# A change to a kernel

A Trainium2 kernel in raw Bass. Each change is traced through the code before it is run; then its result is given, and at the end why.

## The inputs

The reference program's inputs, by name, type and shape:

~~~text
L0_attn_x: float32 [8, 1024, 256]
L0_attn_conv1_w: float32 [1024, 1, 5]
L0_attn_conv1_b: float32 [1024]
L0_attn_conv2_w: float32 [256, 4, 5]
L0_attn_conv2_b: float32 [256]
L0_attn_ln0_g: float32 [256]
L0_attn_ln0_b: float32 [256]
L0_attn_Wq: float32 [4, 256, 256]
L0_attn_bq: float32 [4, 256]
L0_attn_Wk: float32 [4, 256, 256]
L0_attn_bk: float32 [4, 256]
L0_attn_Wv: float32 [4, 256, 256]
L0_attn_bv: float32 [4, 256]
L0_attn_lnA_g: float32 [4, 256]
L0_attn_lnA_b: float32 [4, 256]
L0_attn_W1: float32 [256, 1024]
L0_attn_b1: float32 [1024]
L0_attn_W2: float32 [1024, 256]
L0_attn_b2: float32 [256]
L0_attn_ln2_g: float32 [256]
L0_attn_ln2_b: float32 [256]
L0_ffn_fc1_A: float32 [64, 256, 64]
L0_ffn_fc1_B: float32 [64, 64, 1024]
L0_ffn_fc2_A: float32 [64, 1024, 64]
L0_ffn_fc2_B: float32 [64, 64, 256]
L0_ffn_fc1_logits: float32 [64]
L0_ffn_fc2_logits: float32 [64]
~~~

## The kernel

This version passes the check below. Parts that the changes do not touch are left out, as marked.

~~~python
import concourse.bass as bass
from concourse import mybir
from contextlib import ExitStack
F32 = mybir.dt.float32
F32R = mybir.dt.float32r
U32 = mybir.dt.uint32
I32 = mybir.dt.int32
ALU = mybir.AluOpType
ACT = mybir.ActivationFunctionType
P = 128
ENGINES = ("tensor", "vector", "scalar", "gpsimd", "sync")
class Stage:
    def __init__(self, nc, ctx, label):
        self.nc, self.ctx, self.label = nc, ctx, label
        self.queue = {e: [] for e in ENGINES}
# ... lines 16 to 18 left out
    def do(self, engine, make, done=None, after=(), dma=None, apart=False):
        if done is not None:
            if engine not in self.sem:
                self.sem[engine] = self.ctx.enter_context(self.nc.semaphore(f"{self.label}_{engine}"))
                self.count[engine] = 0
            self.count[engine] += 1
            assert done not in self.event, done
            self.event[done] = (engine, self.count[engine])
        if dma is not None:
            if dma not in self.dma_sem:
                tag = "_".join(str(x) for x in dma) if isinstance(dma, tuple) else dma
                self.dma_sem[dma] = self.ctx.enter_context(self.nc.semaphore(f"{self.label}_dma_{tag}"))
                self.dma_count[dma] = 0
                self.dma_engine[dma] = engine
            self.dma_count[dma] += 1
        apart = apart or engine in ("gpsimd", "sync")
        if apart and engine not in self.relay:
            self.relay[engine] = self.ctx.enter_context(self.nc.semaphore(f"{self.label}_relay_{engine}"))
        self.queue[engine].append((make, done, after, dma, apart))
# ... lines 38 to 41 left out
        engine, k = self.event[name]
        n = self.count[engine]
        return self.sem[engine], n, n * (1 - back) + k
    def credit(self, engine, eng):
        if engine in self.sem:
            eng.sem_inc(self.sem[engine], self.count[engine])
        for name, count in self.dma_count.items():
            if self.dma_engine[name] == engine:
                eng.sem_inc(self.dma_sem[name], 16 * count)
    def emit(self, engine, eng, iteration, where_is=None, ops=None):
        seen = {}
        for make, done, after, dma, apart in (self.queue[engine] if ops is None else ops):
            waited = False
            for item in after:
                if isinstance(item, At):
                    stage, name, where, back = item.stage, item.name, item.iteration, 0
                    if isinstance(where, str):
                        where = where_is[where]
                elif isinstance(item, LastUse):
                    stage, name, where, back = item.stage, item.banks.last[item.bank], where_is[item.iteration], 0
                elif isinstance(item, BankFree):
                    stage, name, where, back = self, item.banks.last[item.bank], iteration, 1
                elif isinstance(item, Prev):
                    stage, name, where, back = self, item.name, iteration, 1
                else:
                    stage, name, where, back = self, item, iteration, 0
                sem, per, const = stage.value(name, where, back)
                spot = (stage.label, id(sem), id(where))
                if seen.get(spot, -1) >= const:
                    continue
                seen[spot] = const
                eng.wait_ge(sem, where * per + const)
                waited = True
                if engine == "sync" and not isinstance(iteration, int):
                    eng.sem_inc(self.relay[engine], 1)
                    waited = False
            if waited and apart and not isinstance(iteration, int):
                eng.sem_inc(self.relay[engine], 1)
            inst = make(eng)
            if done is not None:
                inst.then_inc(self.sem[engine], 1)
            if dma is not None:
                inst.then_inc(self.dma_sem[dma], 16)
class Prev:
    def __init__(self, name):
        self.name = name
class At:
    def __init__(self, stage, name, iteration):
        self.stage, self.name, self.iteration = stage, name, iteration
class Banks:
    def __init__(self, tensors):
        self.tensors, self.turn, self.last = tensors, 0, {}
    def take(self, reader):
        b = self.turn % len(self.tensors)
        self.turn += 1
        free = self.last.get(b, None)
        self.last[b] = reader
        return self.tensors[b], (free if free is not None else BankFree(self, b))
class BankFree:
    def __init__(self, banks, bank):
        self.banks, self.bank = banks, bank
class LastUse:
    def __init__(self, stage, banks, bank, iteration):
        self.stage, self.banks, self.bank, self.iteration = stage, banks, bank, iteration
def mm(out, lhsT, rhs, start=True, stop=True):
    return lambda e: e.matmul(out, lhsT, rhs, start=start, stop=stop)
def mm3(parts):
    def make(e):
        for out, (wh, wl), (xh, xl), start, stop in parts:
            e.matmul(out, wh, xh, start=start, stop=False)
            e.matmul(out, wh, xl, start=False, stop=False)
# ... lines 113 to 119 stand in the diff
    MT = G // P
    CP = H // 32
    TILES = MT * S
    LANES = 2
    HB = 4
    xg = x.rearrange("b (g s) c -> b g s c", s=S)
    ctx = ExitStack()
    with ctx:
        sb = lambda n, s, d=F32: ctx.enter_context(nc.sbuf_tensor(n, s, d))
        pb = lambda n, s: ctx.enter_context(nc.psum_tensor(n, s, F32))
        band1 = sb("band1", [P, CP * HB * P])
        band1_hi = sb("band1_hi", [P, CP * HB, P], F32R)
        band1_lo = sb("band1_lo", [P, CP * HB, P], F32R)
        band2 = sb("band2", [P, CP * HB, 3, 32])
        bias1 = sb("bias1", [P, CP * HB])
        bias2 = sb("bias2", [P, CP])
        gain = sb("gain0", [P, H])
        shift = sb("shift0", [P, H])
        identity = sb("identityA", [P, P])
# ... lines 139 to 143 left out
        hidden = sb("hidden", [P, 2, HB, G + 2])
        convT = sb("convT", [P, 2, G])
        y = [sb(f"yA{l}", [P, TILES, H]) for l in range(LANES)]
        h = [sb(f"hA{l}", [P, TILES, H]) for l in range(LANES)]
        stats = sb("statsA", [P, LANES, TILES, 6])
        moments = sb("momentsA", [P, LANES, TILES, 2])
        var_eps = sb("var_epsA", [P, LANES, TILES])
        rstd = sb("rstdA", [P, LANES, TILES])
        xt_ps = [pb(f"xt_ps{i}", [P, 2, G]) for i in range(2)]
        hid_ps = [pb(f"hid_ps{i}", [P, 2, G]) for i in range(3)]
        conv_ps = pb("conv_ps", [P, 512])
        back_ps = [pb(f"back_ps{i}", [P, MT, P]) for i in range(2)]
        setup = Stage(nc, ctx, "convset")
        work = Stage(nc, ctx, "conv")
        tail = Stage(nc, ctx, "convtail")
        PARTS = 4
# ... lines 160 to 169 stand in the diff
        b1f = lambda t: t[:, :, :].rearrange("p b n -> p (b n)")
        for k in range(PARTS):
            cols = slice(k * width, (k + 1) * width)
            setup.do("vector", lambda e, c=cols: e.tensor_copy(b1f(band1_hi)[:, c], band1[:, c]), done=("hi", k),
                     after=[("band1", k)])
            setup.do("vector", lambda e, c=cols: e.tensor_tensor(
# ... lines 176 to 183 left out
        def load(l, reg):
# ... lines 185 to 187 left out
            def copy(p0, p1, mt, w0, w1, s0, g0):
                def make(e):
                    src = xg[bass.ds(b(e), 1), g0:g0 + p1 - p0, s0:s0 + w1 - w0, :]
# ... lines 191 to 209 left out
        def earlier(kind, n, ring):
            return [(kind, n - ring)] if n >= ring else [Prev((kind, n - ring + n_steps))]
        def to_channels(n):
# ... lines 213 to 228 left out
            flat = lambda t: t[:, :, :].rearrange("p a g -> p (a g)")
# ... lines 230 to 235 left out
        def conv1(n):
            l, cp = steps[n]
            r = n % 2
            for cg in range(2):
# ... lines 240 to 248 left out
                for j in range(2):
                    blk = 2 * cg + j
                    work.do("scalar", lambda e, j=j, blk=blk, bank=bank: e.activation(
# ... lines 252 to 254 left out
                        after=[("hid", k), At(setup, "bias1", 0)] + earlier("conv", n, 2))
        def conv2(n):
            l, cp = steps[n]
            r = n % 2
            for d in range(3):
                for blk in range(HB):
# ... lines 261 to 267 stand in the diff
        def to_tokens(n):
            l, cp = steps[n]
            r = n % 2
            bank = back_ps[r]
            for mt in range(MT):
                work.do("tensor", lambda e, mt=mt: e.transpose(bank[:, mt, :], convT[:, r, mt * P:(mt + 1) * P],
# ... lines 274 to 286 left out
        def finish(l):
            stage = (work, tail)[l]
            last = ("y", (l + 1) * CP - 1)
            return layernorm_pieces(
                stage, l, [y[l][:, t, :] for t in range(TILES)], [h[l][:, t, :] for t in range(TILES)],
                stats[:, l], moments[:, l], var_eps[:, l], rstd[:, l], minus_half, 1e-12, gain[:, :], shift[:, :],
                ready=[At(work, last, "same iteration") if l else last], free=[Prev(("h0", l))], done=("ln", l),
                first=[At(setup, "small", 0), At(setup, "half", 0)], step=TILES // 2)
        for l in range(LANES):
            def store(e, l=l):
                b = reg[e] * LANES + l
# ... lines 298 to 303 stand in the diff
        marks = []
        for n in range(n_steps + 3):
            if n < n_steps:
# ... lines 307 to 320 left out
        for piece in pieces:
            before = {e: len(tail.queue[e]) for e in ENGINES if e != "sync"}
            piece()
            parts.append({e: tail.queue[e][before[e]:] for e in before})
        (store_0,), (store_1,) = work.queue["sync"], tail.queue["sync"]
        loads = []
        for l in range(LANES):
# ... lines 328 to 333 stand in the diff
                def put(eng, stage, i, ops):
                    reg[eng] = i
                    stage.emit(name, eng, i, {"iteration before": i - 1, "same iteration": i}, ops)
                def steps(eng, i, first=False):
                    at = 0
                    for mark, part in zip(marks, parts):
                        put(eng, work, i, work.queue[name][at:mark[name]])
# ... lines 341 to 346 stand in the diff
                        put(eng, work, 0, loads[l])
                    put(eng, work, 1, loads[0])
                    put(eng, work, 0, [store_0])
                    put(eng, work, 1, loads[1])
                    with eng.Fori(1, trips - 1) as i:
                        put(eng, tail, i - 1, [store_1])
                        put(eng, work, i + 1, loads[0])
                        put(eng, work, i, [store_0])
                        put(eng, work, i + 1, loads[1])
                    put(eng, tail, trips - 2, [store_1])
                    put(eng, work, trips - 1, [store_0])
                    put(eng, tail, trips - 1, [store_1])
                    for stage, l in ((work, 0), (tail, 1)):
# ... lines 360 to 368 stand in the diff
                    steps(eng, 0, first=True)
                    with eng.Fori(1, trips) as i:
                        steps(eng, i)
                    for part in parts:
                        put(eng, tail, trips - 1, part[name])
# ... lines 374 to 376 left out
def attention_phase(nc, h_in, h_out, T, H, wqkv, rows, bq, bk, rope, tables):
    B = h_in.shape[0]
    L = wqkv.shape[0] - 1
    TILES = T // P
    DUOS = TILES // 2
    CB = H // P
    NH = 16
    HD = H // NH
    HB = P // HD
    LANES = 2
    TQ = 512
    QH = T // TQ
    BV, GAIN, SHIFT = range(3)
    ROWS = 3
    HT = TILES // QH
    ctx = ExitStack()
    with ctx:
        sb = lambda n, s, d=F32: ctx.enter_context(nc.sbuf_tensor(n, s, d))
        pb = lambda n, s: ctx.enter_context(nc.psum_tensor(n, s, F32))
# ... lines 396 to 402 left out
        cos_k = sb("cos_k", [P, TILES, H])
        sin_k = sb("sin_k", [P, TILES, H])
        cos_q = sb("cos_q", [P, CB, T])
        sin_q = sb("sin_q", [P, CB, T])
        identity = sb("identityB", [P, P])
# ... lines 408 to 410 left out
        ones = sb("onesB", [P, P])
# ... lines 412 to 427 left out
        G = sb("G", [P, CB, H + 1])
# ... lines 429 to 438 left out
        stats = sb("statsB", [P, TILES, 6])
        moments = sb("momentsB", [P, TILES, 2])
        var_eps = sb("var_epsB", [P, TILES])
        rstd = sb("rstdB", [P, TILES])
        banks = Banks([pb(f"bank{i}", [P, 512]) for i in range(5)])
        g_ps = [pb(f"g_ps{i}", [P, 512]) for i in range(CB)]
        m_ps = pb("m_ps", [P, 512])
        setup = Stage(nc, ctx, "attset")
        pair = Stage(nc, ctx, "attpair")
        lay = Stage(nc, ctx, "att")
        k_bank = {}
        reg = {}
        two = lambda a: a.unsqueeze(1).broadcast_to([P, 2, a.shape[-1]])
        w3 = wqkv.rearrange("l p (c n) -> l p c n", c=CB)
        for dst, src in ((identity, tables["eye"]), (bqs, bq), (bks, bk)):
            setup.do("scalar", lambda e, d=dst, s=src: e.dma_start(d[:, :], s), dma="first")
        setup.do("scalar", lambda e: e.dma_start(w_raw[:, :, :], w3[0, :, :, 0:2 * H]), dma="w0")
        for name, dst, src in (("cos_k", cos_k, rope["cos_k"]), ("sin_k", sin_k, rope["sin_k"]),
                               ("cos_q", cos_q, rope["cos_q"]), ("sin_q", sin_q, rope["sin_q"])):
            setup.do("scalar", lambda e, d=dst, s=src: e.dma_start(d[:, :, :].rearrange("p a b -> p (a b)"), s), dma=name)
        for dst, src in ((rot, tables["rot"]), (kv_mask, tables["kv_mask"]), (head_mask, tables["head_mask"])):
# ... lines 460 to 474 left out
        def row(which, at=0, n=H):
# ... lines 476 to 484 left out
        def split_h(s, half, stage=None, blocks=range(CB)):
# ... lines 486 to 509 left out
        def project(s, half, which, col, bias, dst, used, sums=None, small=()):
# ... lines 511 to 528 left out
        def keys(s, half, small=()):
# ... lines 530 to 562 left out
        def gram(s, u, small=()):
# ... lines 564 to 638 left out
        def outputs(s, u, small=(), adder="gpsimd"):
# ... lines 640 to 656 left out
        def moments_of(s, half):
            sl = slice(HT * half, HT * (half + 1))
            for t in range(HT * half, HT * (half + 1)):
                lay.do("vector", lambda e, t=t: e.bn_stats(stats[:, t, :], y[:, t, :]), done=("stats", s, t),
                       after=[("y", s, t // 2)])
            for t in range(HT * half, HT * (half + 1)):
                lay.do("vector", lambda e, t=t: e.bn_aggr(moments[:, t, :], stats[:, t, :]), done=("mom", s, t),
                       after=[("stats", s, t)], apart=True)
            lay.do("vector", lambda e: e.tensor_scalar(var_eps[:, sl], moments[:, sl, 1], 1e-12, None, ALU.add),
                   done=("var", s, half), after=[("mom", s, HT * (half + 1) - 1)])
            lay.do("gpsimd", lambda e: e.tensor_tensor(rstd[:, sl], var_eps[:, sl], minus_half[:, 0:HT], ALU.pow),
                   done=("rstd", s, half), after=[("var", s, half), At(setup, "half", 0)])
# ... lines 669 to 677 left out
        def finish_on_vector(s, half):
            tiles = range(HT * half, HT * (half + 1))
            for t in tiles:
                lay.do("vector", lambda e, t=t: e.scalar_tensor_tensor(
                    y[:, t, :], y[:, t, :], moments[:, t, 0:1], row(GAIN)(e), ALU.subtract, ALU.mult),
                    done=("centred", s, t), after=[("mom", s, t)])
            for t in tiles:
                lay.do("vector", lambda e, t=t: e.scalar_tensor_tensor(
                    h[s][:, t, 0:H], y[:, t, :], rstd[:, t:t + 1], row(SHIFT)(e), ALU.mult, ALU.add),
                    done=("ln", s, half) if t == tiles[-1] else ("ln_part", s, t),
                    after=[("rstd", s, half), ("centred", s, t), ("G", s, DUOS - 1)])
# ... lines 689 to 734 left out
        small = denominators(0)
# ... lines 736 to 766 left out
        small = denominators(1)
        outputs(0, 3, small, adder="vector")
        between(small, len(small))
        turned_kv(1)
        split_h(0, 0, blocks=range(1, CB))
        moments_of(0, 1)
# ... lines 773 to 792 stand in the diff
                    where = {"pair": i, "last layer": i * L + (L - 1), "layer before": i * L - 1}
                    reg[eng] = (i, layer)
                    pair.emit(name, eng, i, where, ops)
                def layers(eng, i):
                    if lay.queue[name]:
# ... lines 798 to 800 left out
                def transfers(eng):
# ... lines 802 to 813 left out
                    for s in range(LANES):
                        sem, per, const = pair.value(("sent", s), 0)
                        eng.wait_ge(sem, (B // LANES - 1) * per + const)
                def program(eng):
# ... lines 818 to 823 left out
                    else:
                        with eng.Fori(0, B // LANES) as i:
                            emit_pair(eng, i, pair.queue[name])
                            layers(eng, i)
# ... lines 828 to 834 stand in the diff
    LANES = 2
    TOK = T // LANES
    TILES = TOK // P
    GEL = 5
    B2, GAIN, SHIFT = range(3)
    ctx = ExitStack()
    with ctx:
        sb = lambda n, s, d=F32: ctx.enter_context(nc.sbuf_tensor(n, s, d))
        split = lambda n, s: (sb(n + "_hi", s, F32R), sb(n + "_lo", s, F32R))
# ... lines 844 to 878 stand in the diff
            setup.do("sync", lambda e, src=src, w=w_in: e.dma_start(w, src), dma=("w", n))
# ... lines 880 to 885 stand in the diff
        h_rows = h_in.rearrange("b p (m f) -> b m p f", m=LANES)
        x_rows = x.rearrange("b (m p s) c -> b m p (s c)", m=LANES, p=P)
        o_rows = out.rearrange("b (m p s) c -> b m p (s c)", m=LANES, p=P)
        pick = lambda e, a, s: a[bass.ds(reg[e], 1), s].rearrange("a p f -> (a p) f")
        now = lambda name: At(ahead, name, "this batch")
        before = lambda name: At(work, name, "batch before")
# ... lines 892 to 898 left out
        def transposes(k, s):
            src = (hs, x1)[k][s]
# ... lines 901 to 1014 left out
        with nc.Block() as block:
            def body(name):
                def batch(eng, i, last=False):
                    reg[eng] = i
                    work.emit(name, eng, i, {"this batch": i}, work.queue[name][:mark[name]])
                    if not last:
                        reg[eng] = i + 1
                        ahead.emit(name, eng, i + 1, {"batch before": i})
# ... lines 1023 to 1032 stand in the diff
                        batch(eng, i)
                    batch(eng, B - 1, last=True)
                    if name == "sync":
                        for s in range(LANES):
                            sem, per, const = work.value(("out_sent", s), 0)
                            eng.wait_ge(sem, (B - 1) * per + const)
# ... lines 1039 to 1072 stand in the diff
        AT = (sb("AT_hi", [P, 2, 1024], F32R), sb("AT_lo", [P, 2, 1024], F32R))
# ... lines 1074 to 1118 stand in the diff
            A_d, B_d = comp[bases[f][0]], comp[bases[f][1]]
            d_in, d_out = A_d.shape[1], B_d.shape[2]
            MB = d_in // P
            NW = min(512, d_out)
            WA = min(512, d_in)
            A_BANKS = d_in // WA
# ... lines 1125 to 1127 left out
            def chosen_number(e, f, q, half):
                if (e, q, half) not in number:
                    number[e, q, half] = e.value_load(picks[0:1, bass.ds(reg[e] * 4 + (f * K + 2 * q + half), 1)],
                                                      min_val=0, max_val=N - 1)
                return number[e, q, half]
            def load_pair(f, q, stage, a_rows, B_d, MB, d_out):
                for half in range(2):
# ... lines 1135 to 1146 stand in the diff
                             after=[ready, free], apart=True)
                    stage.do("vector", lambda e: e.scalar_tensor_tensor(lo, src, weight(e), hi.bitcast(F32),
                                                                        ALU.mult, ALU.subtract), done=done_lo, after=[done_hi])
                else:
                    stage.do("scalar", lambda e: e.activation(hi, src, ACT.Copy), done=done_hi, after=[ready, free])
                    stage.do("vector", lambda e: e.tensor_tensor(lo, src, hi.bitcast(F32), ALU.subtract), done=done_lo,
                             after=[done_hi])
            def prepare(f, q, stage, MB, WA, A_BANKS, d_out, small_a, work):
                weight = lambda e: w_col[:, f, bass.ds(reg[e] * 2 + q, 1)]
                multiplied = Prev(("mm", 1)) if q else At(work, ("mm", 0), "before")
                for m in range(MB):
                    at = m * P
# ... lines 1159 to 1172 stand in the diff
                    for n in range(d_out // NW):
                        at = m * d_out + n * NW
                        parts.append((acc[at // 512][:, at % 512:at % 512 + NW],
# ... lines 1176 to 1189 left out
        for f, (hi, lo) in enumerate((up, down)):
            for i in range(4):
                cols = slice(i * 512, (i + 1) * 512)
                fl = lambda t: t[:, :, :].rearrange("p a b -> p (a b)")[:, cols]
                last = At(stages[f][0][1], ("mm", 1), K // 4 - 1)
# ... lines 1195 to 1200 left out
        def wait_for(eng, stage, name, iteration=0):
            sem, per, const = stage.value(name, iteration)
            eng.wait_ge(sem, iteration * per + const)
        with nc.Block() as block:
            def body(name):
                def group(eng, f, i, last=False):
                    (ahead, work), mark, _ = stages[f]
                    emit = lambda ops: (number.clear(), work.emit(name, eng, i, {"this": i}, ops))
                    reg[eng] = i
                    emit(work.queue[name][:mark[name]])
                    if not last:
                        reg[eng] = i + 1
                        number.clear()
                        ahead.emit(name, eng, i + 1, {"before": i})
# ... lines 1215 to 1222 stand in the diff
                        work.credit(name, eng)
# ... lines 1224 to 1249 stand in the diff
                        post[f].emit(name, eng, 0)
                return program
            for name in ENGINES:
                getattr_block(block, name)(body(name))
def layernorm_pieces(stage, key, ins, outs, stats, moments, var_eps, rstd, minus_half, eps, gain, shift,
# ... lines 1255 to 1290 left out
    steps = (measure, centre, apply) if gain is not None else (measure, apply)
    return [lambda f=f, a=a: f(a, min(a + step, n)) for f in steps for a in range(0, n, step)]
def fixed(operand, e):
    return operand(e) if callable(operand) else operand
def getattr_block(block, name):
# ... lines 1296 to 1306 stand in the diff
    x = f("x")
    H = x.shape[2]
    c1, c2 = f("conv1_w"), f("conv2_w")
    d = {"x": x}
    w1 = c1.reshape(H // 16, 2, 8, 4, 5)
    b1 = np.zeros((8, 2, 8, H // 16, 2, 4, 8, 4), c1.dtype)
# ... lines 1313 to 1318 left out
    w2 = c2.reshape(H // 8, 8, 4, 5)
# ... lines 1320 to 1328 left out
    bias1 = f("conv1_b").reshape(H // 8, 32).T
    d["bias1"] = np.ascontiguousarray(np.tile(bias1, (4, 1)))
    bias2 = f("conv2_b").reshape(H // 32, 4, 1, 8)
# ... lines 1332 to 1334 left out
    L, T = w.shape[0], x.shape[1]
# ... lines 1336 to 1340 left out
    inv = (np.float32(1) / np.float32(10000) ** (np.arange(0, H, 2, dtype=np.float32) / np.float32(H))).astype(np.float32)
# ... lines 1342 to 1345 left out
    rows = lambda a: np.ascontiguousarray(order(a).reshape(T // 128, 128, H).transpose(1, 0, 2).reshape(128, -1))
    cols = lambda a: np.ascontiguousarray(order(a).reshape(T, H).T.reshape(2, 128, T).transpose(1, 0, 2).reshape(128, -1))
# ... lines 1348 to 1362 left out
    logits = np.stack([g("fc1_logits"), g("fc2_logits")])
    d["logits"], d["logit_col"] = logits.reshape(1, -1), np.ascontiguousarray(logits.T)
    n = np.arange(64, dtype=np.float32)
    d["index"] = np.concatenate([n[:, None], np.tile(n[None, :32], (64, 1))], axis=1)
# ... lines 1367 to 1379 left out
    shape = inputs["L0_attn_x"].shape
    t["out"] = nc.dram_tensor("out_0", shape, _mybir.dt.float32, kind="ExternalOutput").ap()
    rows = (shape[0], 128, shape[1] * shape[2] // 128)
    t["h0"] = nc.dram_tensor("h0", rows, _mybir.dt.float32, kind="Internal").ap()
    t["h4"] = nc.dram_tensor("h4", rows, _mybir.dt.float32, kind="Internal").ap()
# ... lines 1385 to 1387 left out
~~~

## The check

Each version is built for the chip and then run in the instruction-level simulator with its race detector on. The run must end, and the outputs must be finite and agree with the reference within bounds. A version can fail by a data race, a semaphore race, a deadlock, NaN or inf, wrong values, a read of memory that it has not written, or a refusal by the build. The simulator fills memory that was never written with NaN and refuses most reads of bytes that still belong to an earlier tile.

## Change 1, to the kernel above

~~~diff
--- before.py
+++ after.py
@@ -113,7 +113,7 @@
             last = e.matmul(out, wl, xh, start=False, stop=stop)
         return last
     return make
-def conv_phase(nc, x, bands1, bands2, conv1_b, conv2_b, ln0, eye, h0):
+def conv_phase(nc, x, bands1, bands2, conv1_b, conv2_b, ln0, eye, h0, comp, tri, w_col, picks):
     B, N, H = x.shape
     S, W, TAPS_AHEAD = 4, 8, 2
     G = N // S
@@ -160,10 +160,14 @@
         width = CP * HB * P // PARTS
         setup.do("scalar", lambda e: e.dma_start(identity[:, :], eye), dma="identity")
         setup.do("scalar", lambda e: e.dma_start(bias1[:, :], conv1_b), dma="bias1")
-        for k in range(PARTS):
-            cols = slice(k * width, (k + 1) * width)
-            setup.do("scalar", lambda e, c=cols: e.dma_start(band1[:, c], bands1[:, c]), dma=("band1", k))
-        setup.do("scalar", lambda e: e.dma_start(band2[:, :, :, :].rearrange("p b d n -> p (b d n)"), bands2), dma="small")
+        half2 = CP * HB * 3 * 32 // 2
+        flat2 = band2[:, :, :, :].rearrange("p b d n -> p (b d n)")
+        for dst, src, n, k in ((band1, bands1, width, 0), (flat2, bands2, half2, 0), (band1, bands1, width, 1),
+                               (flat2, bands2, half2, 1), (band1, bands1, width, 2), (band1, bands1, width, 3)):
+            cols = slice(k * n, (k + 1) * n)
+            setup.do("scalar", lambda e, d=dst, s=src, c=cols: e.dma_start(d[:, c], s[:, c]),
+                     dma=("band1" if src is bands1 else "band2", k),
+                     after=[At(work, ("x", 0), 0)] if (dst is flat2 or k) else [])
         setup.do("scalar", lambda e: e.dma_start(bias2[:, :], conv2_b), dma="small")
         setup.do("scalar", lambda e: e.dma_start(gain[:, :], ln0[0:1, :].partition_broadcast(P)), dma="small")
         setup.do("scalar", lambda e: e.dma_start(shift[:, :], ln0[1:2, :].partition_broadcast(P)), dma="small")
@@ -261,7 +265,7 @@
                     work.do("tensor", mm(conv_ps[32 * blk:32 * blk + 32, 0:G], band2[:, 4 * cp + blk, d, :],
                                          hidden[:, r, blk, d:d + G], d == 0, d == 2),
                             done=("conv", n) if d == 2 and blk == HB - 1 else None,
-                            after=[("hidden", 2 * n + 1), At(setup, "small", 0), At(setup, "pad2", 0), At(setup, "pad3", 0)] + earlier("convT", n, 1))
+                            after=[("hidden", 2 * n + 1), At(setup, ("band2", 2 * cp // CP), 0), At(setup, "pad2", 0), At(setup, "pad3", 0)] + earlier("convT", n, 1))
             work.do("vector", lambda e: e.tensor_scalar(convT[:, r, :], conv_ps[:, 0:G], bias2[:, cp:cp + 1], None,
                                                         ALU.add),
                     done=("convT", n), after=[("conv", n), At(setup, "small", 0)] + earlier("back", n, 2))
@@ -298,6 +302,8 @@
                 return e.dma_start(h0[bass.ds(b, 1), :, :].rearrange("a p f -> (a p) f"),
                                    h[l][:, :, :].rearrange("p t c -> p (t c)"))
             (work, tail)[l].do("sync", store, dma=("h0", l), after=[("ln", l)])
+        ranks = rank_stage(nc, ctx, comp, tri, w_col, picks, back_ps[0][:, :, :].rearrange("p a b -> p (a b)"),
+                           back_ps[1][:, :, :].rearrange("p a b -> p (a b)"))
         reg = {}
         pieces = finish(0)
         pieces.insert(4, lambda: None)
@@ -328,6 +334,10 @@
             work.queue["sync"] = []
             load(l, reg)
             loads.append(work.queue["sync"])
+        splits = setup.queue["vector"]
+        band_splits = []
+        for k in range(1, PARTS):
+            band_splits += [splits[2 * k:2 * k + 2], []]
         trips = B // LANES
         with nc.Block() as block:
             def body(name):
@@ -341,6 +351,8 @@
                         at = mark[name]
                         if not first:
                             put(eng, tail, i - 1, part[name])
+                        elif name == "vector":
+                            put(eng, setup, 0, band_splits.pop(0) if band_splits else [])
                     put(eng, work, i, work.queue[name][at:])
                 def transfers(eng):
                     for l in range(LANES):
@@ -360,9 +372,13 @@
                         sem, per, const = stage.value(("h0", l), 0)
                         eng.wait_ge(sem, (trips - 1) * per + const)
                 def program(eng):
-                    for stage in (setup, work, tail):
+                    for stage in (setup, work, tail, ranks):
                         stage.credit(name, eng)
-                    setup.emit(name, eng, 0)
+                    early = {"vector": 2, "scalar": 3}.get(name, len(setup.queue[name]))
+                    put(eng, setup, 0, setup.queue[name][:early])
+                    put(eng, ranks, 0, ranks.queue[name])
+                    if name == "scalar":
+                        put(eng, setup, 0, setup.queue[name][early:])
                     if name == "sync":
                         transfers(eng)
                         return
@@ -773,20 +789,21 @@
         finish_on_vector(0, 1)
         outputs(1, 0)
         outputs(1, 1)
-        moments_of(1, 0)
         outputs(1, 2, adder="vector")
         outputs(1, 3, adder="vector")
         split_h(0, 1)
+        moments_of(1, 0)
+        moments_of(1, 1)
         normalise(1, 0)
+        finish_on_vector(1, 1)
         affine(1, 0)
-        moments_of(1, 1)
-        finish_on_vector(1, 1)
         for half in range(QH):
             split_h(0, half, pair)
         for s in range(LANES):
             def store(e, s=s):
                 return e.dma_start(batch(e, h_out, s), h[s][:, :, 0:H])
-            pair.do("sync", store, dma=("sent", s), after=[At(lay, ("ln", s, 1), "last layer")])
+            pair.do("sync", store, dma=("sent", s), after=[
+                At(lay, ("ln", s, half), "last layer") for half in range(QH)])
         with nc.Block() as block:
             def body(name):
                 def emit_pair(eng, i, ops, layer=None):
@@ -828,7 +845,7 @@
                 return program
             for name in ENGINES:
                 getattr_block(block, name)(body(name))
-def ffn_phase(nc, x, h_in, out, w1, b1, w2, rows2, comp, eye, tri):
+def ffn_phase(nc, x, h_in, out, w1, b1, w2, rows2, comp, eye, w_col, picks):
     B, T, H = x.shape
     F = w1.shape[1] // (H // P)
     CB, FB = H // P, F // P
@@ -844,35 +861,18 @@
         up = [split("up0", [P, CB, F]), split("up1", [P, CB, F])]
         down = [split("down0", [P, FB, H]), split("down1", [P, FB, H])]
         identity = sb("identityC", [P, P])
-        compose_phase(nc, up[1], down[1], comp, identity, eye, tri)
-        pb = lambda n, s: ctx.enter_context(nc.psum_tensor(n, s, F32))
         b1s = sb("b1s", [P, FB])
         vec = sb("vecC", [P, 3 * H])
         minus_half = sb("minus_halfC", [P, TILES])
-        hs = [sb(f"hC{s}", [P, TILES, H]) for s in range(LANES)]
         x_both = sb("xC", [P, LANES, TILES, H])
-        xs = [x_both[:, s, :, :] for s in range(LANES)]
-        y = [sb(f"yC{s}", [P, TILES, H]) for s in range(LANES)]
-        x1 = [sb(f"x1{s}", [P, TILES, H]) for s in range(LANES)]
-        aT = [split(f"aT{s}", [P, CB, TOK]) for s in range(LANES)]
-        act = [split(f"act{s}", [P, FB, TOK]) for s in range(LANES)]
         gel = sb("gel", [P, GEL, TOK])
         zero = sb("zeroC", [P, 512], F32R)
-        stats = sb("statsC", [P, LANES, TILES, 6])
-        moments = sb("momentsC", [P, LANES, TILES, 2])
-        var_eps = sb("var_epsC", [P, LANES, TILES])
-        rstd = sb("rstdC", [P, LANES, TILES])
-        turn = [pb(f"turn{i}", [P, TOK]) for i in range(CB)]
-        banks = Banks([pb(f"bankC{i}", [P, 512]) for i in range(6)])
         setup = Stage(nc, ctx, "ffnset")
-        ahead = Stage(nc, ctx, "ffnahead")
-        work = Stage(nc, ctx, "ffn")
-        reg = {}
+        flat = lambda t: t[:, :, :].rearrange("p a b -> p (a b)")
         setup.do("scalar", lambda e: e.dma_start(b1s[:, :], b1), dma="consts")
         setup.do("scalar", lambda e: e.dma_start(vec[:, :], rows2.partition_broadcast(P)), dma="consts")
         setup.do("gpsimd", lambda e: e.memset(minus_half[:, :], -0.5), done="half")
         setup.do("gpsimd", lambda e: e.memset(zero[:, :].bitcast(F32), 0.0), done="zero")
-        flat = lambda t: t[:, :, :].rearrange("p a b -> p (a b)")
         for n, (src, (hi, lo)) in enumerate(((w1, up[0]), (w2, down[0]))):
             w_in = (gel[:, :, :].rearrange("p a b -> p (a b)"), x_both[:, :, :, :].rearrange("p s a b -> p (s a b)"))[n]
             w_in = w_in[:, 0:src.shape[1]]
@@ -880,6 +880,23 @@
             setup.do("scalar", lambda e, d=flat(hi), w=w_in: e.activation(d, w, ACT.Copy), done=("w_hi", n), after=[("w", n)])
             setup.do("vector", lambda e, d=flat(lo), g=flat(hi), w=w_in: e.tensor_tensor(d, w, g.bitcast(F32), ALU.subtract),
                      done=("w_lo", n), after=[("w_hi", n)])
+        compose_phase(nc, up[1], down[1], comp, identity, eye, w_col, picks, setup)
+        pb = lambda n, s: ctx.enter_context(nc.psum_tensor(n, s, F32))
+        hs = [sb(f"hC{s}", [P, TILES, H]) for s in range(LANES)]
+        xs = [x_both[:, s, :, :] for s in range(LANES)]
+        y = [sb(f"yC{s}", [P, TILES, H]) for s in range(LANES)]
+        x1 = [sb(f"x1{s}", [P, TILES, H]) for s in range(LANES)]
+        aT = [split(f"aT{s}", [P, CB, TOK]) for s in range(LANES)]
+        act = [split(f"act{s}", [P, FB, TOK]) for s in range(LANES)]
+        stats = sb("statsC", [P, LANES, TILES, 6])
+        moments = sb("momentsC", [P, LANES, TILES, 2])
+        var_eps = sb("var_epsC", [P, LANES, TILES])
+        rstd = sb("rstdC", [P, LANES, TILES])
+        turn = [pb(f"turn{i}", [P, TOK]) for i in range(CB)]
+        banks = Banks([pb(f"bankC{i}", [P, 512]) for i in range(6)])
+        ahead = Stage(nc, ctx, "ffnahead")
+        work = Stage(nc, ctx, "ffn")
+        reg = {}
         weights = [At(setup, ("w_lo", 1), 0)]
         consts = [At(setup, "consts", 0), At(setup, "half", 0)]
         vrow = lambda k: vec[:, k * H:(k + 1) * H]
@@ -1023,10 +1040,8 @@
                         reg[eng] = i
                     work.emit(name, eng, i, {"this batch": i}, work.queue[name][mark[name]:])
                 def program(eng):
-                    setup.credit(name, eng)
                     ahead.credit(name, eng)
                     work.credit(name, eng)
-                    setup.emit(name, eng, 0)
                     reg[eng] = 0
                     ahead.emit(name, eng, 0, {"batch before": -1})
                     with eng.Fori(0, B - 1) as i:
@@ -1039,34 +1054,74 @@
                 return program
             for name in ENGINES:
                 getattr_block(block, name)(body(name))
-def compose_phase(nc, up, down, comp, identity, eye, tri):
-    logits, bases, R = comp["logits"], (("A1", "B1"), ("A2", "B2")), 64
-    N = 64
-    K = 32
+def rank_stage(nc, ctx, comp, tri, w_col, picks, rows_ps, picks_ps):
+    logits = comp["logits"]
+    N = logits.shape[1] // 2
+    K = picks.shape[1] // 2
+    R = P // 2
+    sb = lambda n, s, d=F32: ctx.enter_context(nc.sbuf_tensor(n, s, d))
+    row = sb("logit_row", [N, 2, N])
+    col = sb("logit_col", [N, 2])
+    before = sb("before", [N, N])
+    index = sb("index", [N, 1 + K])
+    more = sb("more", [N, 2, N])
+    same = sb("same", [N, 2, N])
+    rank = sb("rank", [N, 2])
+    top = sb("top", [N, 2])
+    expo = sb("expo", [N, 2])
+    chosen = sb("chosen", [N, 2])
+    onesN = sb("onesN", [N, P])
+    weight = sb("weight", [N, 2, P])
+    place = sb("place", [N, 2, K])
+    inv_sum = sb("inv_sum", [P, 2])
+    total = sb("total", [P, 2])
+    w_row = sb("w_row", [P, 2, K])
+    pre = Stage(nc, ctx, "rank")
+    pre.do("scalar", lambda e: e.dma_start(row[:, :, :].rearrange("n a b -> n (a b)"), logits.partition_broadcast(N)), dma="in")
+    pre.do("scalar", lambda e: e.dma_start(col[:, :], comp["logit_col"]), dma="in")
+    pre.do("scalar", lambda e: e.dma_start(before[:, :], tri), dma="in")
+    pre.do("scalar", lambda e: e.dma_start(index[:, :], comp["index"]), dma="in")
+    pre.do("gpsimd", lambda e: e.memset(onesN[:, :], 1.0), done="ones")
+    V = lambda make, done=None, after=(): pre.do("vector", make, done=done, after=after)
+    for f in range(2):
+        V(lambda e, f=f: e.tensor_scalar(more[:, f, :], row[:, f, :], col[:, f:f + 1], None, ALU.is_gt), ("more", f), ["in"])
+        V(lambda e, f=f: e.scalar_tensor_tensor(same[:, f, :], row[:, f, :], col[:, f:f + 1], before[:, :],
+                                                ALU.is_equal, ALU.mult), ("same", f), [])
+    X = mybir.AxisListType.X
+    V(lambda e: e.tensor_tensor(more[:, :, :], more[:, :, :], same[:, :, :], ALU.add), "both", [("same", 1)])
+    V(lambda e: e.tensor_reduce(rank[:, :], more[:, :, :], X, ALU.add), "rank", ["both"])
+    V(lambda e: e.tensor_reduce(top[:, :], row[:, :, :], X, ALU.max), "top", [])
+    V(lambda e: e.tensor_scalar(chosen[:, :], rank[:, :], float(K), None, ALU.is_lt), "chosen", ["rank"])
+    V(lambda e: e.tensor_tensor(expo[:, :], col[:, :], top[:, :], ALU.subtract), "less_top", ["top"])
+    pre.do("scalar", lambda e: e.activation(expo[:, :], expo[:, :], ACT.Exp), done="exp", after=["less_top"])
+    V(lambda e: e.tensor_tensor(expo[:, :], expo[:, :], chosen[:, :], ALU.mult), "kept", ["exp", "chosen"])
+    for f in range(2):
+        V(lambda e, f=f: e.tensor_scalar(weight[:, f, :], onesN[:, :], expo[:, f:f + 1], None, ALU.mult), ("weight", f), ["kept", "ones"])
+        V(lambda e, f=f: e.tensor_scalar(place[:, f, :], index[:, 1:1 + K], rank[:, f:f + 1], None, ALU.is_equal), ("place", f), ["in"])
+    for f in range(2):
+        pre.do("tensor", mm(rows_ps[:, f * K:(f + 1) * K], weight[:, f, :], place[:, f, :]), done=("w_row", f),
+               after=[("place", 1)])
+        pre.do("tensor", mm(picks_ps[0:1, f * K:(f + 1) * K], index[:, 0:1], place[:, f, :]), done=("pick", f),
+               after=[])
+    V(lambda e: e.tensor_copy(w_row[:, :, :].rearrange("p a b -> p (a b)"), rows_ps[:, 0:2 * K]), "w_row", [("pick", 1)])
+    V(lambda e: e.tensor_copy(picks[:, :], picks_ps[0:1, 0:2 * K]), "picks", [])
+    V(lambda e: e.tensor_reduce(total[:, :], w_row[:, :, :], X, ALU.add), "total", ["w_row"])
+    V(lambda e: e.reciprocal(inv_sum[:, :], total[:, :]), "inv", ["total"])
+    for f in range(2):
+        for half in range(2):
+            rows = slice(R * half, R * half + R)
+            V(lambda e, f=f, half=half, rows=rows: e.tensor_scalar(
+                w_col[rows, f, :], w_row[rows, f, :].rearrange("p (a two) -> p a two", two=2)[:, :, half],
+                inv_sum[rows, f:f + 1], None, ALU.mult), ("w_col", f, half), ["inv"])
+    return pre
+def compose_phase(nc, up, down, comp, identity, eye, w_col, picks, setup):
+    bases = (("A1", "B1"), ("A2", "B2"))
+    N, _, R = comp["A1"].shape
+    K = picks.shape[1] // 2
     ctx = ExitStack()
     with ctx:
         sb = lambda n, s, d=F32: ctx.enter_context(nc.sbuf_tensor(n, s, d))
         pb = lambda n, s: ctx.enter_context(nc.psum_tensor(n, s, F32))
-        row = sb("logit_row", [N, 2, N])
-        col = sb("logit_col", [N, 2])
-        before = sb("before", [N, N])
-        index = sb("index", [N, 1 + K])
-        more = sb("more", [N, 2, N])
-        same = sb("same", [N, 2, N])
-        rank2 = sb("rank2", [N, 2, 2])
-        rank = sb("rank", [N, 2])
-        top = sb("top", [N, 2])
-        expo = sb("expo", [N, 2])
-        chosen = sb("chosen", [N, 2])
-        onesN = sb("onesN", [N, P])
-        weight = sb("weight", [N, 2, P])
-        place = sb("place", [N, 2, K])
-        inv_sum = sb("inv_sum", [P, 2])
-        total = sb("total", [P, 2])
-        w_row = sb("w_row", [P, 2, K])
-        w_col = sb("w_col", [P, 2, K // 2])
-        picks_f = sb("picks_f", [1, 2 * K])
-        picks = sb("picks", [1, 2 * K], I32)
         zero = sb("zero", [P, 512], F32R)
         A = sb("Abuf", [P, 2, 8, 2, R])
         Bm = sb("Bbuf", [P, 2, 1024])
@@ -1074,45 +1129,9 @@
         Bs = (sb("Bs_hi", [P, 2, 1024], F32R), sb("Bs_lo", [P, 2, 1024], F32R))
         acc = [pb(f"acc{i}", [P, 512]) for i in range(4)]
         t_ps = [pb(f"t_ps{i}", [P, 512]) for i in range(4)]
-        pre = Stage(nc, ctx, "rank")
-        pre.do("sync", lambda e: e.dma_start(row[:, :, :].rearrange("n a b -> n (a b)"), logits.partition_broadcast(N)), dma="in")
-        pre.do("sync", lambda e: e.dma_start(col[:, :], comp["logit_col"]), dma="in")
-        pre.do("sync", lambda e: e.dma_start(before[:, :], tri), dma="in")
-        pre.do("sync", lambda e: e.dma_start(index[:, :], comp["index"]), dma="in")
-        pre.do("sync", lambda e: e.dma_start(identity[:, :], eye), dma="in")
-        pre.do("gpsimd", lambda e: e.memset(onesN[:, :], 1.0), done="ones")
-        pre.do("gpsimd", lambda e: e.memset(zero[:, :].bitcast(F32), 0.0), done="zero")
-        V = lambda make, done=None, after=(): pre.do("vector", make, done=done, after=after)
-        for f in range(2):
-            V(lambda e, f=f: e.tensor_scalar(more[:, f, :], row[:, f, :], col[:, f:f + 1], None, ALU.is_gt), ("more", f), ["in"])
-            V(lambda e, f=f: e.scalar_tensor_tensor(same[:, f, :], row[:, f, :], col[:, f:f + 1], before[:, :],
-                                                    ALU.is_equal, ALU.mult), ("same", f), [])
-        X = mybir.AxisListType.X
-        V(lambda e: e.tensor_tensor(more[:, :, :], more[:, :, :], same[:, :, :], ALU.add), "both", [("same", 1)])
-        V(lambda e: e.tensor_reduce(rank[:, :], more[:, :, :], X, ALU.add), "rank", ["both"])
-        V(lambda e: e.tensor_reduce(top[:, :], row[:, :, :], X, ALU.max), "top", [])
-        V(lambda e: e.tensor_scalar(chosen[:, :], rank[:, :], float(K), None, ALU.is_lt), "chosen", ["rank"])
-        V(lambda e: e.tensor_tensor(expo[:, :], col[:, :], top[:, :], ALU.subtract), "less_top", ["top"])
-        pre.do("scalar", lambda e: e.activation(expo[:, :], expo[:, :], ACT.Exp), done="exp", after=["less_top"])
-        V(lambda e: e.tensor_tensor(expo[:, :], expo[:, :], chosen[:, :], ALU.mult), "kept", ["exp", "chosen"])
-        for f in range(2):
-            V(lambda e, f=f: e.tensor_scalar(weight[:, f, :], onesN[:, :], expo[:, f:f + 1], None, ALU.mult), ("weight", f), ["kept", "ones"])
-            V(lambda e, f=f: e.tensor_scalar(place[:, f, :], index[:, 1:1 + K], rank[:, f:f + 1], None, ALU.is_equal), ("place", f), ["in"])
-        for f in range(2):
-            pre.do("tensor", mm(t_ps[0][:, f * K:(f + 1) * K], weight[:, f, :], place[:, f, :]), done=("w_row", f),
-                   after=[("place", 1)])
-            pre.do("tensor", mm(t_ps[1][0:1, f * K:(f + 1) * K], index[:, 0:1], place[:, f, :]), done=("pick", f),
-                   after=[])
-        V(lambda e: e.tensor_copy(w_row[:, :, :].rearrange("p a b -> p (a b)"), t_ps[0][:, 0:2 * K]), "w_row", [("pick", 1)])
-        V(lambda e: e.tensor_copy(picks[:, :], t_ps[1][0:1, 0:2 * K]), "picks", [])
-        V(lambda e: e.tensor_reduce(total[:, :], w_row[:, :, :], X, ALU.add), "total", ["w_row"])
-        V(lambda e: e.reciprocal(inv_sum[:, :], total[:, :]), "inv", ["total"])
-        for f in range(2):
-            for half in range(2):
-                rows = slice(R * half, R * half + R)
-                V(lambda e, f=f, half=half, rows=rows: e.tensor_scalar(
-                    w_col[rows, f, :], w_row[rows, f, :].rearrange("p (a two) -> p a two", two=2)[:, :, half],
-                    inv_sum[rows, f:f + 1], None, ALU.mult), ("w_col", f, half), ["inv"])
+        start = Stage(nc, ctx, "compstart")
+        start.do("scalar", lambda e: e.dma_start(identity[:, :], eye), dma="identity")
+        start.do("gpsimd", lambda e: e.memset(zero[:, :].bitcast(F32), 0.0), done="zero")
         reg, number = {}, {}
         stages = []
         for f in range(2):
@@ -1135,12 +1154,13 @@
                     def load_a(e, half=half):
                         k = chosen_number(e, f, q, half)
                         return e.dma_start(A[:, q, 0:MB, half, :], a_rows[bass.ds(k, 1)].rearrange("a p o r -> (a p) o r"))
+                    stage.do("sync", load_a, dma=("A", q), after=[Prev(("AT_ps", q))])
+                for half in range(2):
                     def load_b(e, half=half):
                         k = chosen_number(e, f, q, half)
                         return e.dma_start(Bm[R * half:R * half + R, q, 0:d_out],
                                            B_d[bass.ds(k, 1)].rearrange("a r n -> (a r) n"))
-                    for load in (load_a, load_b):
-                        stage.do("sync", load, dma=("AB", q), after=[Prev(("AT_ps", q)), Prev(("B_lo", q))])
+                    stage.do("sync", load_b, dma=("B", q), after=[Prev(("B_lo", q))])
             def split_with(stage, weight, hi, lo, src, done_hi, done_lo, ready, free):
                 if weight:
                     stage.do("scalar", lambda e: e.activation(hi, src, ACT.Copy, scale=weight(e)), done=done_hi,
@@ -1159,14 +1179,14 @@
                     stage.do("tensor", lambda e, m=m, at=at: e.transpose(
                         t_ps[2 * q + at // 512][:, at % 512:at % 512 + P], A[:, q, m, :, :].rearrange("p h r -> p (h r)"),
                         identity[:, :]), done=("AT_ps", q) if m == MB - 1 else None,
-                        after=[("AB", q), Prev(("AT_lo", q, A_BANKS - 1))])
+                        after=[("A", q), Prev(("AT_lo", q, A_BANKS - 1))])
                 for i in range(A_BANKS):
                     hi, lo = (t[:, q, i * WA:(i + 1) * WA] for t in AT)
                     split_with(stage, weight if small_a else None, hi, lo, t_ps[2 * q + i][:, 0:WA],
                                ("AT_hi", q, i), ("AT_lo", q, i), ("AT_ps", q), multiplied)
                 hi, lo = (t[:, q, 0:d_out] for t in Bs)
                 split_with(stage, None if small_a else weight, hi, lo, Bm[:, q, 0:d_out],
-                           ("B_hi", q), ("B_lo", q), ("AB", q), multiplied)
+                           ("B_hi", q), ("B_lo", q), ("B", q), multiplied)
             def multiply(q, MB, NW, A_BANKS, d_out, slots):
                 parts = []
                 for m in range(MB):
@@ -1215,8 +1235,9 @@
                         reg[eng] = i
                     emit(work.queue[name][mark[name]:])
                 def program(eng):
-                    pre.credit(name, eng)
-                    pre.emit(name, eng, 0)
+                    for stage in (start, setup):
+                        stage.credit(name, eng)
+                    start.emit(name, eng, 0)
                     for f in range(2):
                         (ahead, work), mark, _ = stages[f]
                         ahead.credit(name, eng)
@@ -1224,26 +1245,23 @@
                         post[f].credit(name, eng)
                         if name == "tensor":
                             if f == 0:
-                                wait_for(eng, pre, "zero")
-                                wait_for(eng, pre, "picks")
+                                wait_for(eng, start, "zero")
+                                wait_for(eng, start, "identity")
                             else:
                                 wait_for(eng, post[0], ("lo", 3))
                             for i in range(4):
                                 eng.matmul(acc[i][:, :], zero[:, 0:P], zero[:, :], start=True, stop=False)
-                        if name in ("scalar", "vector"):
-                            wait_for(eng, pre, ("w_col", 1, 1))
                         if name == "scalar" and f == 1:
                             wait_for(eng, stages[0][0][1], ("mm", 1), K // 4 - 1)
-                        if name == "sync":
-                            wait_for(eng, pre, "picks")
-                            if f == 1:
-                                (ahead0, work0), _, banks0 = stages[0]
-                                for q, stage in enumerate((ahead0, work0)):
-                                    wait_for(eng, stage, ("AT_ps", q), K // 4 - 1)
-                                    wait_for(eng, stage, ("B_lo", q), K // 4 - 1)
+                        if name == "sync" and f == 1:
+                            for q, stage in enumerate(stages[0][0]):
+                                wait_for(eng, stage, ("AT_ps", q), K // 4 - 1)
+                                wait_for(eng, stage, ("B_lo", q), K // 4 - 1)
                         reg[eng] = 0
                         number.clear()
                         ahead.emit(name, eng, 0, {"before": -1})
+                        is_load = lambda op: op[3] is not None
+                        setup.emit(name, eng, 0, ops=[op for op in setup.queue[name] if is_load(op) == (f == 0)])
                         with eng.Fori(0, K // 4 - 1) as i:
                             group(eng, f, i)
                         group(eng, f, K // 4 - 1, last=True)
@@ -1296,11 +1314,14 @@
     return {"tensor": block.tensor, "vector": block.vector, "scalar": block.scalar,
             "gpsimd": block.gpsimd, "sync": block.sync}[name]
 def build(nc, t):
-    conv_phase(nc, t["x"], t["bands1"], t["bands2"], t["bias1"], t["bias2"], t["ln0"], t["eye"], t["h0"])
-    attention_phase(nc, t["h0"], t["h4"], t["x"].shape[1], t["x"].shape[2], t["wqkv"], t["rows"], t["bq"], t["bk"],
-                    {n: t[n] for n in ("cos_k", "sin_k", "cos_q", "sin_q")}, t)
     comp = {n: t[n] for n in ("logits", "logit_col", "index", "A1", "B1", "A2", "B2")}
-    ffn_phase(nc, t["x"], t["h4"], t["out"], t["w1"], t["b1"], t["w2"], t["rows2"], comp, t["eye"], t["tri"])
+    K = comp["index"].shape[1] - 1
+    with nc.sbuf_tensor("w_col", [P, 2, K // 2], F32) as w_col, nc.sbuf_tensor("picks", [1, 2 * K], I32) as picks:
+        conv_phase(nc, t["x"], t["bands1"], t["bands2"], t["bias1"], t["bias2"], t["ln0"], t["eye"], t["h0"],
+                   comp, t["tri"], w_col, picks)
+        attention_phase(nc, t["h0"], t["h4"], t["x"].shape[1], t["x"].shape[2], t["wqkv"], t["rows"], t["bq"], t["bk"],
+                        {n: t[n] for n in ("cos_k", "sin_k", "cos_q", "sin_q")}, t)
+        ffn_phase(nc, t["x"], t["h4"], t["out"], t["w1"], t["b1"], t["w2"], t["rows2"], comp, t["eye"], w_col, picks)
 def layout(inputs):
     import numpy as np
     f = lambda n: np.ascontiguousarray(inputs["L0_attn_" + n])
~~~

### Trace

1. Hunks in order.
   - `conv_phase` gains comp, tri, w_col, picks.
   - Scalar setup DMAs become band1 parts and band2 halves. The late ones wait on `("x", 0)`.
   - conv2 waits on `("band2", 2 * cp // CP)` instead of `"small"`.
   - `rank_stage` borrows PSUM `back_ps[0]` and `back_ps[1]`.
   - Vector band splits 1..3 move into the first trip.
   - Conv emission is cut at `early`.
   - In attention, the pieces of s=1 are reordered and the store waits on both halves.
   - ffn: setup buffers are allocated before `compose_phase`, and setup is credited and emitted there.
   - Compose: ranking is removed, a `start` stage is added, and `("AB", q)` splits into `("A", q)` and `("B", q)`.
   - `build` holds w_col and picks around all phases.

2. Scalar setup DMAs. The queue begins identity, bias1, band1 part 0, so `"scalar": 3` cuts exactly there. The fourth entry is band2 half 0, waiting `At(work, ("x", 0), 0)`. Can scalar block the x load? The load is issued by sync, `put(eng, work, 0, loads[l])`, and its Prev waits are met at trip 0 by credits. The load's dma name is in left-out lines. The count is final because `load(l, reg)` runs before the Block. No cycle shows.

3. Band2 halves. `half2` is CP*HB*3*32/2 columns. Block `4 * cp + blk` lies in the first half for cp < CP/2, and `2 * cp // CP` gives 0 there and 1 above. With CP=8, cp 3 gives 0 and cp 4 gives 1. bias2 keeps its `"small"` wait on the convT instruction, and `finish` keeps it for gain and shift. That covers every reader of the old group.

4. Vector setup. `early` 2 emits hi 0 and lo 0. `band_splits` holds entries 2..7 of the queue with empty lists between, so parts 1, 2, 3 go out after pieces 0, 2, 4 of the first trip. `layernorm_pieces` gives three functions over two ranges, at least six pieces, so index 4 exists. The program for vector runs once, and `first=True` is used once, so no pop is repeated.

5. Could vector wait for conv work that needs a split still behind it? Each part covers CP/4 = 2 cp values for CP=8, so steps 0 and 1 need only part 0. The marks and conv1's waits are in left-out lines. If the marks fall one per step, the splits stand after steps 0, 2, 4, while their uses begin at steps 2, 4, 6. That spacing gives no cycle; the exact spacing is not visible. Any vector setup entry beyond the eighth would be lost, but the lines that could add one are left out.

6. Rank stage data. Four scalar DMAs share `"in"` and every reader waits for the whole count. Exp waits `"less_top"`; vector reaches it after hi 0 and lo 0, whose DMA scalar issued earlier. `"kept"` then waits `["exp", "chosen"]`. The tensor engine waits `("place", 1)`, whose count includes both weights. In the same bank, the second `start=True` clears bits only; nothing accumulates on the first block, so its data survive.

7. Are `back_ps` reads finished before the first transposes overwrite them? `"total"` waits `"w_row"`, `"inv"` waits `"total"`, and the w_col instructions wait `"inv"`. The count of `"total"` is above that of `"picks"`, so that wait covers both PSUM reads. These precede all conv work on vector, and `convT` comes from vector later. The transposes read convT, so their data dependence carries the order; the wait text itself is left out. PE and vector therefore do not meet in these banks.

8. Rank operands: the matmul output in PSUM is read by vector only; gpsimd touches only onesN in SBUF. The names `w_col` and `picks` are the outer tensors, written in full: two 64-row halves, and `picks[:, :]`. The extra SBUF per partition is about 4 KiB, and the conv total cannot be formed.

9. Removed waits: scalar and vector on `("w_col", 1, 1)`, and sync and tensor on `"picks"`. Writers are now in the conv Block, readers in compose, two Blocks later. Is that ordered? h0 carries the same pattern: sync waits the final store of conv, then other phases reuse SBUF. Independently, the conv output stores depend on vector work after w_col, sync waits for `("h0", l)`, attention reads h0, and its output gates the sync wait on `("sent", s)`. For sync, that chain reaches picks. For scalar and vector that chain runs on through attention's own work following the h0 loads. The outer `with` keeps the two tensors from being reallocated.

10. Attention. Vector now does `moments_of(1, 0)` and `moments_of(1, 1)`, then finish(1,1). Does rstd(1,1) overwrite a value still needed? Its half was last read by `finish_on_vector(0, 1)`, which is earlier on vector, and `("var", 1, 1)` follows it. Half 0 gets moments later than before. The gpsimd rstd instructions depend only on vector and on the setup event `"half"`.

11. With `affine(1, 0)` last, a wait on `("ln", 1, 1)` no longer covers half 0. The store now names both halves, which closes that path. Whether the next layer's y writers name both halves is in left-out lines.

12. Compose loads. `load_a` waits `Prev(("AT_ps", q))`, the last transpose reading A. `load_b` waits `Prev(("B_lo", q))`, and B_lo waits B_hi, so both Bm readers are done. Each new semaphore counts two DMAs, 32 per trip; consumers wait for all 32. The Trainium skill's DMA page warns about two in-flight DMAs on one semaphore, but here the full sum is awaited. For f=1, sync waits AT_ps and B_lo at trip K//4-1 = 7 for both q.

13. Compose start. Tensor waits `"zero"` and `"identity"` before its zeroing matmuls, and the later transposes follow in the queue. Those were the other things the old `"picks"` wait stood for.

14. ffn setup. `op[3]` is the dma field, so f=0 emits loads and f=1 emits activations, subtractions and memsets; each op goes out once. `w_hi` waits `("w", n)`, `w_lo` waits `w_hi`. Credit is given once, in compose, and removed from the later program, so later `At(setup, ..., 0)` thresholds n+k still match. The Stage is on the ffn context, so its semaphores live on. gel and x_both are allocated before compose, so compose buffers cannot overlap them. A [P, 2, 8, 2, 64] fp32 is 8 KiB, Bm 8, AT 16, Bs 16, zero 2: 50 KiB, in place of hs, y, x1, aT and act, which now come later.

15. Forecast. No certain fault stands in the printed lines. The riskiest new access is the compose read of w_col and picks without a wait; the outer `with` keeps both tensors from being reallocated, and the completed phase chain through h0 is one thing that orders it. The remaining doubt is hidden waits around the reordered layer-norm pieces and the split spacing, where a race or a deadlock would be the likely form. The version is expected to pass.

Verdict before the run: it passes the check (chance of passing: 71 in 100).

### Result

The version passed the check.

## Why change 1 passed

A near version failed with a data race:

~~~text
RaceCondition: Single-core race (core 0)
WRITE(hB1) without proper synchronization with prior op READ(hB1) that updates attpair_dma_sent_1 to 32, but this WRITE only waited on attpair_dma_sent_1 >= 16. The prior op is SDMA packets on HWDGE queue of SP (qSPDynamicHW) engines 0,1,2,3,4,5,6,7,8,9,10,11,12,13,14,15 (#84 on engine 0).
[cut]
~~~

From that version to this one:

~~~diff
--- before.py
+++ after.py
@@ -803,5 +803,6 @@
             def store(e, s=s):
                 return e.dma_start(batch(e, h_out, s), h[s][:, :, 0:H])
-            pair.do("sync", store, dma=("sent", s), after=[At(lay, ("ln", s, 1), "last layer")])
+            pair.do("sync", store, dma=("sent", s), after=[
+                At(lay, ("ln", s, half), "last layer") for half in range(QH)])
         with nc.Block() as block:
             def body(name):
~~~

The easiest place to break was the store of `h[1]`. The change moves `finish_on_vector(1, 1)` ahead of `affine(1, 0)`, so `("ln", 1, 1)` can be reached while half 0 of `hB1` is still being written. The store reads `h[s][:, :, 0:H]`, both halves.

The line that keeps it right is `At(lay, ("ln", s, half), "last layer") for half in range(QH)`. The near version differs only there and waits on `("ln", s, 1)` alone.

Its message has a WRITE of `hB1` after the store's READ, which takes `attpair_dma_sent_1` to 32. `credit` gives 16 for the one store in that group and the first store adds 16, so 32 is the first pair's store. The write had waited only for 16, the credit. It was therefore not ordered after that read; likely it is the `affine(1, 0)` write of the last layer. The message does not name the instruction, and the body of `affine` is left out.

The rule comes from the message and the code: a wait on one completion covers another write only if that write is ordered before it.

On a chip. No chip run of this version is shown, and a pass in the simulator leaves that open.

The trace in hindsight. The forecast was right. Step 11 decided it: it saw that `("ln", 1, 1)` "no longer covers half 0" and closed it with the two-half wait, which is what the near run shows. Step 15 nevertheless named the reads of `w_col` and `picks` as riskiest.

Step 13 is false in "the other things the old "picks" wait stood for": zero had its own `wait_for(eng, pre, "zero")`; behind `"picks"` stood the identity load, in group `"in"`, and vector's reads of `t_ps[0]` and `t_ps[1]`, which the transposes later overwrite. Step 13 missed those reads; the change removes the need for that order by ranking in `back_ps`.

Steps 2, 4, 5, 7 and 11 leaned on left-out lines, and step 9's order for scalar and vector on attention work not printed. The pass settles, for the simulator only, the doubts about split spacing, the next layer's writers and the unwaited reads of `w_col` and `picks`.

To carry over. When pieces that write parts of one buffer are reordered, check every wait that named only the formerly last piece: a store that reads the whole buffer must wait on each piece unless the other writes are ordered before a completion that it does wait on, or another line orders them.
